# A change to a kernel

A Trainium2 kernel in raw Bass. Each change is traced through the code before it is run; then its result is given, and at the end why.

## The inputs

The reference program's inputs, by name, type and shape:

~~~text
dense_ctx: float32 [2048, 16]
ids: int32 [2048, 27]
tbl_0: float32 [1250, 128]
tbl_1: float32 [1250, 128]
tbl_2: float32 [125000, 128]
tbl_3: float32 [1250, 128]
tbl_4: float32 [1000, 128]
tbl_5: float32 [1000, 128]
tbl_6: float32 [12500, 128]
tbl_7: float32 [1250, 128]
tbl_8: float32 [1000, 128]
tbl_9: float32 [12500, 128]
tbl_10: float32 [1000, 128]
tbl_11: float32 [1000, 128]
tbl_12: float32 [12500, 128]
tbl_13: float32 [1250, 128]
tbl_14: float32 [1250, 128]
tbl_15: float32 [1250, 128]
tbl_16: float32 [12500, 128]
tbl_17: float32 [1000, 128]
tbl_18: float32 [12500, 128]
tbl_19: float32 [12500, 128]
tbl_20: float32 [1000, 128]
tbl_21: float32 [12500, 128]
tbl_22: float32 [1250, 128]
tbl_23: float32 [1000, 128]
tbl_24: float32 [1000, 128]
tbl_25: float32 [1000, 128]
tbl_26: float32 [12500, 128]
W_top1: float32 [367, 512]
b_top1: float32 [512]
W_top2: float32 [512, 256]
b_top2: float32 [256]
W_top3: float32 [256, 1]
~~~

## The kernel

This version passes the check below.

~~~python
import concourse.bass as bass
from concourse import mybir
from contextlib import ExitStack
import numpy as np
P = 128
FEATURES = 27
DIM = 128
DENSE = 16
HALVES = 2
MACRO = HALVES * P
N_ONE_HOT = 9
def feature_order(table_rows):
    smallest = sorted(range(len(table_rows)), key=lambda f: (table_rows[f], f))[:N_ONE_HOT]
    one_hot = sorted(smallest)
    return [f for f in range(len(table_rows)) if f not in one_hot], one_hot
def pair_rows(order):
    rows = []
    for j in range(1, len(order)):
        for i in range(j):
            lo, hi = min(order[i], order[j]), max(order[i], order[j])
            rows.append(hi * (hi - 1) // 2 + lo)
    return rows
def build(nc, dense, ids, ids_t, tables, w1, b1, w2, b2, w3, out):
    f32, f32r, i32 = mybir.dt.float32, mybir.dt.float32r, mybir.dt.int32
    ALU, ACT = mybir.AluOpType, mybir.ActivationFunctionType
    batch = ids.shape[0]
    MACROS = batch // MACRO
    gathered, one_hot = feature_order([t.shape[0] for t in tables])
    NG, NO = len(gathered), len(one_hot)
    CHUNKS = 8
    ROWS_P = tables[one_hot[0]].shape[0] // CHUNKS
    HID1, HID2 = w2.shape
    NI = FEATURES - 1
    BLOCK = 32
    NJ = FEATURES - 1
    QUADS = P // 4
    BANK = 512
    BANKS = 2
    QB = QUADS // BANKS
    PAIRS = FEATURES * NJ // 2
    K1 = PAIRS + DENSE + 1
    KC = -(-K1 // P)
    K_LAST = K1 - (KC - 1) * P
    N1, N2 = HID1 // P, HID2 // P
    XP, OHR = 4, 8
    TB = -(-NG // 4)
    UPM = 2 * TB + NO
    GROUPS = [(k, min(2, NO - k)) for k in range(0, NO, 2)]
    STEPS = [(k, n, c) for k, n in GROUPS for c in range(CHUNKS)]
    OPM = len(STEPS)
    HEAD = OHR
    EARLY = GROUPS[len(GROUPS) // 2][0]
    EARLY = GROUPS[len(GROUPS) // 2][0]
    ACT_PACKS = 19
    STAGES = 4
    EARLY_ROWS = 4 * (TB - 1)
    UNITS = MACROS + 1
    assert OPM % OHR == 0 and QB * NJ <= BANK and QUADS == BLOCK
    ctx = ExitStack()
    with ctx:
        def sb(name, shape, dt=f32):
            return ctx.enter_context(nc.sbuf_tensor(name, shape, dt))
        def sem(name):
            return ctx.enter_context(nc.semaphore(name))
        ident = sb("ident", [P, P])
        first_row = sb("first_row", [P, 1])
        table_hi = [sb(f"table_hi{k}", [P, CHUNKS, DIM], f32r) for k in range(NO)]
        table_lo = [sb(f"table_lo{k}", [P, CHUNKS, DIM], f32r) for k in range(NO)]
        index = [sb(f"index{h}", [P, FEATURES], i32) for h in range(HALVES)]
        rows = [sb(f"rows{h}", [P, NG * DIM]) for h in range(HALVES)]
        id_rows = sb("id_rows", [P, NO, MACRO], i32)
        id_steps = sb("id_steps", [P, NO, MACRO])
        hot = [sb(f"hot{s}", [P, 2, MACRO], f32r) for s in range(OHR)]
        waiting = sb("waiting", [P, NO, P])
        emb = [sb(f"emb{h}", [P, QUADS, 4, FEATURES]) for h in range(HALVES)]
        byj = sb("byj", [P, HALVES, NJ, BLOCK])
        free = [emb[1][:, :, :, :].rearrange("p q s f -> p (q s f)")[:, i * CHUNKS * DIM:(i + 1) * CHUNKS * DIM]
                for i in range(STAGES - 1)]
        free += [byj[:, :, :, :].rearrange("p h j i -> p (h j i)")[:, 0:CHUNKS * DIM]]
        stage = [f.rearrange("p (c d) -> p c d", c=CHUNKS) for f in free]
        feats = sb("feats", [P, HALVES, K1])
        feats_t = sb("feats_t", [P, KC, MACRO])
        w1_sb = sb("w1_sb", [P, KC, HID1])
        w2_sb = sb("w2_sb", [P, N1, HID2])
        b2_sb = sb("b2_sb", [P, N2])
        w3_sb = sb("w3_sb", [P, N2])
        h1 = sb("h1", [P, N1, MACRO])
        h2 = sb("h2", [P, N2, MACRO])
        y_row = sb("y_row", [1, MACRO])
        look = [ctx.enter_context(nc.psum_tensor(f"look{i}", [P, BANK], f32)) for i in range(XP)]
        prod = ctx.enter_context(nc.psum_tensor("prod", [P, BANKS, BANK], f32))
        mlp = [ctx.enter_context(nc.psum_tensor(f"mlp{i}", [P, BANK], f32)) for i in range(2)]
        zeroed = sem("zeroed")
        consts_made = sem("consts_made")
        pads_set = sem("pads_set")
        weights_in = sem("weights_in")
        stage_in = [sem(f"stage_in{s}") for s in range(STAGES)]
        hi_made = sem("hi_made")
        lo_made = sem("lo_made")
        index_in = [sem(f"index_in{h}") for h in range(HALVES)]
        gather_open = sem("gather_open")
        rows_in = [sem(f"rows_in{h}") for h in range(HALVES)]
        last_rows_in = [sem(f"last_rows_in{h}") for h in range(HALVES)]
        ids_in = sem("ids_in")
        steps_made = sem("steps_made")
        hot_made = sem("hot_made")
        hot_used = sem("hot_used")
        turned_rows = sem("turned_rows")
        look_read = sem("look_read")
        joined = sem("joined")
        prod_full = sem("prod_full")
        blocks_turned = sem("blocks_turned")
        pairs_packed = sem("pairs_packed")
        last_packed = sem("last_packed")
        dense_in = sem("dense_in")
        turned_full = sem("turned_full")
        turned_read = sem("turned_read")
        l1_full, l1_read = sem("l1_full"), sem("l1_read")
        l2_full, l2_read = sem("l2_full"), sem("l2_read")
        l3_full, l3_read = sem("l3_full"), sem("l3_read")
        y_out = sem("y_out")
        N_WEIGHTS = KC + 4
        block = ctx.enter_context(nc.Block())
        def is_first(m):
            return isinstance(m, int) and m == 0
        def uses(m):
            return NO + m * UPM
        def rows_at(m, h):
            return 0 if h == 0 else TB if is_last(m) else TB + EARLY
        def table_at(k):
            return TB + k if k < EARLY else 2 * TB + k
        def use_before(m, v):
            if v >= XP:
                return uses(m) + (v - XP + 1)
            if is_first(m):
                return max(k for k in range(NO) if k % XP == v % XP) + 1
            return uses(m - 1) + (max(x for x in range(UPM) if x % XP == v % XP) + 1)
        def is_last(m):
            return isinstance(m, int) and m == MACROS - 1
        def over_macros(engine, body):
            body(0)
            body(1)
            with engine.Fori(2, MACROS - 1) as m:
                body(m)
            body(MACROS - 1)
        @block.sync
        def _(sp):
            def load_index(m, h):
                if not is_first(m):
                    sp.wait_ge(turned_rows, (m - 1) * (2 * TB) + (h + 1) * TB)
                sp.dma_start(index[h][:, :], ids[bass.ds(m * MACRO + h * P, P), :]).then_inc(index_in[h], 16)
            def load_ids(m):
                if not is_first(m):
                    sp.wait_ge(steps_made, m)
                src = ids_t[bass.ds(m, 1), :, :]
                sp.dma_start(id_rows[0:ROWS_P, :, :], src.broadcast_to([ROWS_P, NO, MACRO])).then_inc(ids_in, 16)
            def load_stage(k):
                if k >= STAGES:
                    sp.wait_ge(lo_made, k - STAGES + 1)
                sp.dma_start(stage[k % STAGES][0:ROWS_P, :, :],
                             tables[one_hot[k]].rearrange("(p c) d -> p c d", c=CHUNKS)
                             ).then_inc(stage_in[k % STAGES], 16)
            def load_weights():
                for c in range(KC):
                    n = P if c < KC - 1 else K_LAST - 1
                    sp.dma_start(w1_sb[0:n, c, :], w1[c * P:c * P + n, :]).then_inc(weights_in, 16)
                sp.dma_start(w1_sb[K_LAST - 1:K_LAST, KC - 1, :], b1).then_inc(weights_in, 16)
                sp.dma_start(w2_sb[:, :, :], w2.rearrange("(c p) n -> p c n", p=P)).then_inc(weights_in, 16)
                sp.dma_start(b2_sb[:, :], b2).then_inc(weights_in, 16)
                sp.dma_start(w3_sb[:, :], w3).then_inc(weights_in, 16)
            def store_y(u, start, n):
                sp.wait_ge(l3_read, u)
                sp.dma_start(out[bass.ds(start, n), :].rearrange("b o -> o b"),
                             y_row[0:1, 0:n]).then_inc(y_out, 16)
            def macro(m, ids=True):
                if ids:
                    load_ids(m + 2)
                load_index(m + 1, 0)
                if not isinstance(m, int) or m >= 2:
                    store_y(m - 1, (m - 2) * MACRO, MACRO)
                load_index(m + 1, 1)
            load_index(0, 0)
            load_stage(0)
            load_ids(0)
            load_stage(1)
            load_index(0, 1)
            for k in range(2, NO):
                load_stage(k)
            load_ids(1)
            load_weights()
            macro(0)
            macro(1)
            with sp.Fori(2, MACROS - 2) as m:
                macro(m)
            macro(MACROS - 2, ids=False)
            store_y(MACROS - 2, (MACROS - 3) * MACRO, MACRO)
            store_y(MACROS - 1, (MACROS - 2) * MACRO, MACRO)
            for h in range(HALVES):
                store_y(MACROS + h, (MACROS - 1) * MACRO + h * P, P)
            sp.wait_ge(y_out, 16 * UNITS)
        @block.gpsimd
        def _(pool):
            nc.gpsimd.memset(ident[:, :], 0.0).then_inc(zeroed, 1)
            nc.gpsimd.iota(first_row[:, :], pattern=[[0, 1]], base=0, channel_multiplier=CHUNKS,
                           allow_small_or_imprecise_dtypes=True).then_inc(consts_made, 1)
            pool.wait_ge(zeroed, 1)
            nc.gpsimd.affine_select(out=ident[:, :], in_=ident[:, :], compare_op=ALU.not_equal, fill=1.0,
                                    base=0, pattern=[[-1, P]], channel_multiplier=1).then_inc(consts_made, 1)
            def gather_macro(m):
                for h in range(HALVES):
                    pool.wait_ge(index_in[h], m * 16 + 16)
                    if not is_first(m):
                        pool.wait_ge(turned_rows, (m - 1) * (2 * TB) + (h + 1) * TB)
                    pool.sem_inc(gather_open, 1)
                    for g, f in enumerate(gathered):
                        nc.gpsimd.indirect_dma_start(
                            out=rows[h][:, g * DIM:(g + 1) * DIM], out_offset=None, in_=tables[f],
                            in_offset=bass.IndirectOffsetOnAxis(ap=index[h][:, f:f + 1], axis=0),
                        ).then_inc(rows_in[h] if g < EARLY_ROWS else last_rows_in[h], 16)
            over_macros(pool, gather_macro)
        @block.tensor
        def _(pe):
            pe.wait_ge(consts_made, 2)
            pe.wait_ge(pads_set, 2)
            def open_look(m, v):
                pe.wait_ge(look_read, use_before(m, v))
                return look[v % XP]
            def turn_rows(m, h):
                pe.wait_ge(rows_in[h], (m + 1) * (16 * EARLY_ROWS))
                for t in range(TB):
                    if t == TB - 1:
                        pe.wait_ge(last_rows_in[h], (m + 1) * (16 * (NG - EARLY_ROWS)))
                    bank = open_look(m, rows_at(m, h) + t)
                    for g in range(min(4, NG - 4 * t)):
                        at = (4 * t + g) * DIM
                        last = nc.tensor.transpose(bank[:, g * P:(g + 1) * P], rows[h][:, at:at + DIM], ident[:, :])
                    last.then_inc(turned_rows, 1)
            def look_up(m, open_bank, first_table, last_table):
                for x, (k, n, c) in enumerate(STEPS):
                    if not first_table <= k < last_table:
                        continue
                    if c == 0:
                        bank = [open_bank(k + i) for i in range(n)]
                        if is_first(m):
                            pe.wait_ge(lo_made, k + n)
                    pe.wait_ge(hot_made, m * OPM + (x + 1))
                    for i in range(n):
                        seen = hot[x % OHR][0:ROWS_P, i, :]
                        nc.tensor.matmul(bank[i][:, 0:MACRO], table_hi[k + i][0:ROWS_P, c, :], seen,
                                         start=(c == 0), stop=False)
                        last = nc.tensor.matmul(bank[i][:, 0:MACRO], table_lo[k + i][0:ROWS_P, c, :], seen,
                                                start=False, stop=(c == CHUNKS - 1))
                    last.then_inc(hot_used, 1)
            def first_bank_of(k):
                if k >= XP:
                    pe.wait_ge(look_read, k - XP + 1)
                return look[k % XP]
            def products(m, h):
                if not (is_first(m) and h == 0):
                    pe.wait_ge(blocks_turned, m * 2 + h)
                for q in range(QUADS):
                    bank = prod[:, q // QB, 0:NJ * QB].rearrange("p (j q) -> p j q", q=QB)
                    for s in range(4):
                        last = nc.tensor.matmul(bank[BLOCK * s:BLOCK * s + NI, :, q % QB],
                                                emb[h][:, q, s, 0:NI], emb[h][:, q, s, 1:FEATURES],
                                                start=True, stop=True, tile_position=(0, BLOCK * s))
                last.then_inc(prod_full, 1)
            def turn_feats(u, halves, dense_tiles, first=False):
                pe.wait_ge(pairs_packed, u)
                pe.wait_ge(dense_in, dense_tiles * 16)
                for c in range(KC):
                    if c == 2 and not first:
                        pe.wait_ge(l3_read, u - 1)
                    n = min(P, K1 - c * P)
                    for h in halves:
                        at = (c % 2) * MACRO + h * P
                        last = nc.tensor.transpose(mlp[c // 2][0:n, at:at + P], feats[:, h, c * P:c * P + n], ident[:, :])
                    if c % 2 == 1 or c == KC - 1:
                        last.then_inc(turned_full, 1)
            def layer1(u, lo, hi):
                pe.wait_ge(turned_read, u * 2)
                for n in range(N1):
                    for c in range(KC):
                        k = P if c < KC - 1 else K_LAST
                        last = nc.tensor.matmul(mlp[n // 2][:, (n % 2) * MACRO + lo:(n % 2) * MACRO + hi],
                                                w1_sb[0:k, c, n * P:(n + 1) * P], feats_t[0:k, c, lo:hi],
                                                start=(c == 0), stop=(c == KC - 1))
                    if n % 2 == 1:
                        last.then_inc(l1_full, 1)
            def layer2(u, lo, hi):
                pe.wait_ge(l1_read, u * 2)
                for n in range(N2):
                    for c in range(N1):
                        last = nc.tensor.matmul(mlp[0][:, n * MACRO + lo:n * MACRO + hi],
                                                w2_sb[:, c, n * P:(n + 1) * P], h1[:, c, lo:hi],
                                                start=(c == 0), stop=(c == N1 - 1))
                last.then_inc(l2_full, 1)
            def layer3(u, lo, hi):
                pe.wait_ge(l2_read, u)
                for c in range(N2):
                    last = nc.tensor.matmul(mlp[1][0:1, lo:hi], w3_sb[:, c:c + 1], h2[:, c, lo:hi],
                                            start=(c == 0), stop=(c == N2 - 1))
                last.then_inc(l3_full, 1)
            def last_half(h):
                u, lo, hi = MACROS + h, h * P, (h + 1) * P
                if h == HALVES - 1:
                    pe.wait_ge(last_packed, 1)
                turn_feats(u, [h], MACROS)
                layer1(u, lo, hi)
                layer2(u, lo, hi)
                layer3(u, lo, hi)
            def macro(m):
                first, last = is_first(m), is_last(m)
                turn_rows(m, 0)
                if not isinstance(m, int) or m >= 2:
                    layer3(m - 1, 0, MACRO)
                pe.wait_ge(look_read, uses(m) + TB)
                products(m, 0)
                if not first:
                    turn_feats(m, range(HALVES), m, isinstance(m, int) and m == 1)
                if not last:
                    look_up(m + 1, lambda k: open_look(m, table_at(k)), 0, EARLY)
                if not first:
                    if isinstance(m, int):
                        pe.wait_ge(weights_in, 16 * N_WEIGHTS)
                    layer1(m, 0, MACRO)
                if not last:
                    turn_rows(m, 1)
                    look_up(m + 1, lambda k: open_look(m, table_at(k)), EARLY, NO)
                if not first:
                    layer2(m, 0, MACRO)
                if last:
                    layer3(m, 0, MACRO)
                    last_half(0)
                    turn_rows(m, 1)
                pe.wait_ge(look_read, uses(m) + (rows_at(m, 1) + TB))
                pe.wait_ge(joined, m + 1)
                products(m, 1)
            look_up(0, first_bank_of, 0, NO)
            over_macros(pe, macro)
            last_half(1)
        def pack(copy, halves, j):
            at = j * (j - 1) // 2
            return copy(feats[:, halves[0]:halves[1], at:at + j], byj[:, halves[0]:halves[1], j - 1, 0:j])
        @block.scalar
        def _(act):
            def load_dense(m):
                if not is_first(m):
                    act.wait_ge(turned_full, m * 2)
                act.dma_start(feats[:, :, PAIRS:PAIRS + DENSE],
                              dense[bass.ds(m * MACRO, MACRO), :].rearrange("(h p) e -> p h e", p=P)
                              ).then_inc(dense_in, 16)
            def round_tables(k, n):
                for t in range(k, k + n):
                    act.wait_ge(stage_in[t % STAGES], 16 * (t // STAGES + 1))
                    nc.scalar.copy(table_hi[t][0:ROWS_P, :, :], stage[t % STAGES][0:ROWS_P, :, :]).then_inc(hi_made, 1)
            def copy_turned(m, h):
                for t in range(TB):
                    n = min(4, NG - 4 * t)
                    act.wait_ge(turned_rows, m * (2 * TB) + (h * TB + t + 1))
                    nc.scalar.copy(emb[h][:, :, :, 4 * t:4 * t + n].rearrange("p q s f -> p f s q"),
                                   look[(rows_at(m, h) + t) % XP][:, 0:n * P].rearrange("p (f s q) -> p f s q", s=4, q=QUADS)
                                   ).then_inc(look_read, 1)
            def copy_looked_up(m, bank_of, first_table, last_table):
                if first_table == 0 and not is_first(m):
                    act.wait_ge(joined, m)
                for g, (k, n) in enumerate(GROUPS):
                    if not first_table <= k < last_table:
                        continue
                    if is_first(m) and g + 1 < len(GROUPS):
                        round_tables(*GROUPS[g + 1])
                    act.wait_ge(hot_used, m * OPM + (g + 1) * CHUNKS)
                    for i in range(k, k + n):
                        bank = look[bank_of(i) % XP]
                        nc.scalar.copy(emb[0][:, :, :, NG + i].rearrange("p q s -> p s q"),
                                       bank[:, 0:P].rearrange("p (s q) -> p s q", s=4))
                        nc.scalar.copy(waiting[:, i, :], bank[:, P:MACRO]).then_inc(look_read, 1)
            def relu1(u, lo, hi):
                for i in range(2):
                    act.wait_ge(l1_full, u * 2 + (i - 1))
                    nc.scalar.activation(h1[:, 2 * i:2 * i + 2, lo:hi],
                                         mlp[i][:, :].rearrange("p (n b) -> p n b", n=2)[:, :, lo:hi],
                                         ACT.Relu).then_inc(l1_read, 1)
            def relu2(u, lo, hi):
                act.wait_ge(l2_full, u)
                for n in range(N2):
                    done = nc.scalar.activation(h2[:, n, lo:hi], mlp[0][:, n * MACRO + lo:n * MACRO + hi], ACT.Relu,
                                                bias=b2_sb[:, n:n + 1])
                done.then_inc(l2_read, 1)
            def macro(m):
                first, last = is_first(m), is_last(m)
                copy_turned(m, 0)
                if not first:
                    load_dense(m)
                if not last:
                    copy_looked_up(m + 1, table_at, 0, EARLY)
                if not first:
                    relu1(m, 0, MACRO)
                if not last:
                    copy_turned(m, 1)
                    copy_looked_up(m + 1, table_at, EARLY, NO)
                if not first:
                    if isinstance(m, int):
                        act.wait_ge(weights_in, 16 * N_WEIGHTS)
                    relu2(m, 0, MACRO)
                if last:
                    relu1(MACROS, 0, P)
                    relu2(MACROS, 0, P)
                    copy_turned(m, 1)
            load_dense(0)
            round_tables(*GROUPS[0])
            copy_looked_up(0, lambda k: k, 0, NO)
            over_macros(act, macro)
            act.wait_ge(blocks_turned, MACROS * 2)
            for j in range(ACT_PACKS, NJ + 1):
                done = pack(nc.scalar.copy, (1, 2), j)
            done.then_inc(last_packed, 1)
            relu1(UNITS, P, MACRO)
            relu2(UNITS, P, MACRO)
        @block.vector
        def _(dve):
            nc.vector.memset(prod[:, :, :], 0.0).then_inc(pads_set, 1)
            nc.vector.memset(feats[:, :, K1 - 1:K1], 1.0).then_inc(pads_set, 1)
            dve.wait_ge(consts_made, 2)
            def make_steps(m):
                dve.wait_ge(ids_in, m * 16 + 16)
                if not is_first(m):
                    dve.wait_ge(hot_made, m * OPM)
                nc.vector.tensor_scalar(id_steps[0:ROWS_P, :, :], id_rows[0:ROWS_P, :, :],
                                        first_row[0:ROWS_P, 0:1], None, ALU.subtract).then_inc(steps_made, 1)
                dve.wait_ge(steps_made, m + 1)
            def make_rest(k, n):
                for t in range(k, k + n):
                    dve.wait_ge(hi_made, t + 1)
                    nc.vector.tensor_tensor(table_lo[t][0:ROWS_P, :, :], stage[t % STAGES][0:ROWS_P, :, :],
                                            table_hi[t][0:ROWS_P, :, :].bitcast(f32),
                                            ALU.subtract).then_inc(lo_made, 1)
            def make_hot(m, first_step, last_step):
                for x in range(first_step, last_step):
                    k, n, c = STEPS[x]
                    if is_first(m) and c == 0:
                        make_rest(k, n)
                    if not (is_first(m) and x < OHR):
                        dve.wait_ge(hot_used, m * OPM + (x - OHR + 1))
                    nc.vector.tensor_scalar(hot[x % OHR][0:ROWS_P, 0:n, :], id_steps[0:ROWS_P, k:k + n, :],
                                            float(c), None, ALU.is_equal).then_inc(hot_made, 1)
            def copy_feats_t(u, lo, hi):
                dve.wait_ge(turned_full, u * 2 - 1)
                nc.vector.tensor_copy(feats_t[:, 0:2, lo:hi],
                                      mlp[0][:, :].rearrange("p (c b) -> p c b", c=2)[:, :, lo:hi]).then_inc(turned_read, 1)
                dve.wait_ge(turned_full, u * 2)
                nc.vector.tensor_copy(feats_t[0:K_LAST, 2, lo:hi], mlp[1][0:K_LAST, lo:hi]).then_inc(turned_read, 1)
            def turn_blocks(m, h):
                dve.wait_ge(prod_full, m * 2 + (h + 1))
                if h == 0 and not is_first(m):
                    dve.wait_ge(pairs_packed, m)
                nc.vector.transpose(byj[:, h, :, :],
                                    prod[:, :, 0:NJ * QB].rearrange("p b (j q) -> p j b q", q=QB)
                                    ).then_inc(blocks_turned, 1)
            def pack_pairs(tiles, halves, end):
                dve.wait_ge(blocks_turned, tiles)
                for j in range(1, end):
                    done = pack(nc.vector.tensor_copy, halves, j)
                done.then_inc(pairs_packed, 1)
            def join_waiting(m):
                dve.wait_ge(look_read, uses(m))
                if not is_first(m):
                    dve.wait_ge(prod_full, m * 2)
                nc.vector.tensor_copy(emb[1][:, :, :, NG:FEATURES].rearrange("p q s f -> p f s q"),
                                      waiting[:, :, :].rearrange("p f (s q) -> p f s q", s=4)).then_inc(joined, 1)
            def copy_y(u, lo, hi, first=False):
                if not first:
                    dve.wait_ge(y_out, u * 16 - 16)
                dve.wait_ge(l3_full, u)
                nc.vector.tensor_copy(y_row[0:1, 0:hi - lo], mlp[1][0:1, lo:hi]).then_inc(l3_read, 1)
            def macro(m, steps=True):
                if not is_first(m):
                    turn_blocks(m - 1, 1)
                    pack_pairs(m * 2, (0, 2), NJ + 1)
                if not isinstance(m, int) or m >= 2:
                    copy_y(m - 1, 0, MACRO, isinstance(m, int) and m == 2)
                join_waiting(m)
                turn_blocks(m, 0)
                if not is_first(m):
                    copy_feats_t(m, 0, MACRO)
                if not is_last(m):
                    make_hot(m + 1, HEAD, OPM)
                if steps:
                    make_steps(m + 2)
                    make_hot(m + 2, 0, HEAD)
            make_steps(0)
            make_hot(0, 0, OPM)
            make_steps(1)
            make_hot(1, 0, HEAD)
            for m in range(3):
                macro(m)
            with dve.Fori(3, MACROS - 2) as m:
                macro(m)
            macro(MACROS - 2, steps=False)
            macro(MACROS - 1, steps=False)
            pack_pairs(MACROS * 2 - 1, (0, 1), NJ + 1)
            copy_y(MACROS - 1, 0, MACRO)
            copy_feats_t(MACROS, 0, P)
            copy_y(MACROS, 0, P)
            turn_blocks(MACROS - 1, 1)
            pack_pairs(MACROS * 2, (1, 2), ACT_PACKS)
            copy_feats_t(UNITS, P, MACRO)
            copy_y(UNITS, P, MACRO)
def kernel(**inputs):
    import concourse.bacc as bacc
    from concourse.bass_utils import run_bass_kernel_spmd
    nc = bacc.Bacc("TRN2", target_bir_lowering=False, num_devices=1)
    arrays = {}
    def give(name, array):
        array = np.ascontiguousarray(array)
        arrays[f"in_{name}"] = array
        return nc.dram_tensor(f"in_{name}", array.shape, mybir.dt.from_np(array.dtype), kind="ExternalInput").ap()
    tables = [np.asarray(inputs[f"tbl_{f}"]) for f in range(FEATURES)]
    gathered, one_hot = feature_order([t.shape[0] for t in tables])
    w1 = np.asarray(inputs["W_top1"])
    pairs = FEATURES * (FEATURES - 1) // 2
    rows = pair_rows(gathered + one_hot) + list(range(pairs, w1.shape[0]))
    ids = np.asarray(inputs["ids"])
    out = nc.dram_tensor("out_0", (ids.shape[0], 1), mybir.dt.float32, kind="ExternalOutput").ap()
    build(nc, give("dense", inputs["dense_ctx"]), give("ids", ids), give("ids_t", ids[:, one_hot].reshape(-1, MACRO, len(one_hot)).transpose(0, 2, 1)),
          [give(f"tbl_{f}", t) for f, t in enumerate(tables)],
          give("w1", w1[rows]), give("b1", np.asarray(inputs["b_top1"]).reshape(1, -1)),
          give("w2", inputs["W_top2"]), give("b2", np.asarray(inputs["b_top2"]).reshape(-1, P).T),
          give("w3", np.asarray(inputs["W_top3"]).reshape(-1, P).T), out)
    return run_bass_kernel_spmd(nc, [arrays], core_ids=[0]).results[0]["out_0"]
~~~

## The check

Each version is built for the chip and then run in the instruction-level simulator with its race detector on. The run must end, and the outputs must be finite and agree with the reference within bounds. A version can fail by a data race, a semaphore race, a deadlock, NaN or inf, wrong values, a read of memory that it has not written, or a refusal by the build. The simulator fills memory that was never written with NaN and refuses most reads of bytes that still belong to an earlier tile.

## Change 1, to the kernel above

~~~diff
--- before.py
+++ after.py
@@ -45,7 +45,7 @@
     XP, OHR = 4, 8
     TB = -(-NG // 4)
     UPM = 2 * TB + NO
-    GROUPS = [(k, min(2, NO - k)) for k in range(0, NO, 2)]
+    GROUPS = ([(0, 1)] if NO % 2 else []) + [(k, 2) for k in range(NO % 2, NO, 2)]
     STEPS = [(k, n, c) for k, n in GROUPS for c in range(CHUNKS)]
     OPM = len(STEPS)
     HEAD = OHR
@@ -54,7 +54,7 @@
     ACT_PACKS = 19
     STAGES = 4
     EARLY_ROWS = 4 * (TB - 1)
-    UNITS = MACROS + 1
+    N_IDS = 2
     assert OPM % OHR == 0 and QB * NJ <= BANK and QUADS == BLOCK
     ctx = ExitStack()
     with ctx:
@@ -90,6 +90,7 @@
         look = [ctx.enter_context(nc.psum_tensor(f"look{i}", [P, BANK], f32)) for i in range(XP)]
         prod = ctx.enter_context(nc.psum_tensor("prod", [P, BANKS, BANK], f32))
         mlp = [ctx.enter_context(nc.psum_tensor(f"mlp{i}", [P, BANK], f32)) for i in range(2)]
+        half_banks = [[mlp[1], mlp[0]], [look[0], look[1]]]
         zeroed = sem("zeroed")
         consts_made = sem("consts_made")
         pads_set = sem("pads_set")
@@ -137,23 +138,25 @@
             return uses(m - 1) + (max(x for x in range(UPM) if x % XP == v % XP) + 1)
         def is_last(m):
             return isinstance(m, int) and m == MACROS - 1
-        def over_macros(engine, body):
+        def over_macros(engine, body, last_body=None):
             body(0)
             body(1)
             with engine.Fori(2, MACROS - 1) as m:
                 body(m)
-            body(MACROS - 1)
+            (last_body or body)(MACROS - 1)
         @block.sync
         def _(sp):
             def load_index(m, h):
                 if not is_first(m):
                     sp.wait_ge(turned_rows, (m - 1) * (2 * TB) + (h + 1) * TB)
                 sp.dma_start(index[h][:, :], ids[bass.ds(m * MACRO + h * P, P), :]).then_inc(index_in[h], 16)
+            def load_first_ids(first, last):
+                sp.dma_start(id_rows[0:ROWS_P, first:last, :],
+                             ids_t[0:1, first:last, :].broadcast_to([ROWS_P, last - first, MACRO])).then_inc(ids_in, 16)
             def load_ids(m):
-                if not is_first(m):
-                    sp.wait_ge(steps_made, m)
-                src = ids_t[bass.ds(m, 1), :, :]
-                sp.dma_start(id_rows[0:ROWS_P, :, :], src.broadcast_to([ROWS_P, NO, MACRO])).then_inc(ids_in, 16)
+                sp.wait_ge(steps_made, m + (N_IDS - 1))
+                sp.dma_start(id_rows[0:ROWS_P, :, :],
+                             ids_t[bass.ds(m, 1), :, :].broadcast_to([ROWS_P, NO, MACRO])).then_inc(ids_in, 16)
             def load_stage(k):
                 if k >= STAGES:
                     sp.wait_ge(lo_made, k - STAGES + 1)
@@ -168,21 +171,22 @@
                 sp.dma_start(w2_sb[:, :, :], w2.rearrange("(c p) n -> p c n", p=P)).then_inc(weights_in, 16)
                 sp.dma_start(b2_sb[:, :], b2).then_inc(weights_in, 16)
                 sp.dma_start(w3_sb[:, :], w3).then_inc(weights_in, 16)
-            def store_y(u, start, n):
-                sp.wait_ge(l3_read, u)
-                sp.dma_start(out[bass.ds(start, n), :].rearrange("b o -> o b"),
-                             y_row[0:1, 0:n]).then_inc(y_out, 16)
+            def store_y(u, halves=0):
+                sp.wait_ge(l3_read, u + halves)
+                sp.dma_start(out[bass.ds((u - 1) * MACRO, MACRO), :].rearrange("b o -> o b"),
+                             y_row[0:1, :]).then_inc(y_out, 16)
             def macro(m, ids=True):
                 if ids:
                     load_ids(m + 2)
                 load_index(m + 1, 0)
                 if not isinstance(m, int) or m >= 2:
-                    store_y(m - 1, (m - 2) * MACRO, MACRO)
+                    store_y(m - 1)
                 load_index(m + 1, 1)
             load_index(0, 0)
             load_stage(0)
-            load_ids(0)
+            load_first_ids(0, GROUPS[0][1])
             load_stage(1)
+            load_first_ids(GROUPS[0][1], NO)
             load_index(0, 1)
             for k in range(2, NO):
                 load_stage(k)
@@ -193,11 +197,10 @@
             with sp.Fori(2, MACROS - 2) as m:
                 macro(m)
             macro(MACROS - 2, ids=False)
-            store_y(MACROS - 2, (MACROS - 3) * MACRO, MACRO)
-            store_y(MACROS - 1, (MACROS - 2) * MACRO, MACRO)
-            for h in range(HALVES):
-                store_y(MACROS + h, (MACROS - 1) * MACRO + h * P, P)
-            sp.wait_ge(y_out, 16 * UNITS)
+            store_y(MACROS - 2)
+            store_y(MACROS - 1)
+            store_y(MACROS, halves=1)
+            sp.wait_ge(y_out, 16 * MACROS)
         @block.gpsimd
         def _(pool):
             nc.gpsimd.memset(ident[:, :], 0.0).then_inc(zeroed, 1)
@@ -265,80 +268,117 @@
                                                 emb[h][:, q, s, 0:NI], emb[h][:, q, s, 1:FEATURES],
                                                 start=True, stop=True, tile_position=(0, BLOCK * s))
                 last.then_inc(prod_full, 1)
-            def turn_feats(u, halves, dense_tiles, first=False):
+            def turn_chunk(c, h, bank, at):
+                n = min(P, K1 - c * P)
+                return nc.tensor.transpose(bank[0:n, at:at + P], feats[:, h, c * P:c * P + n], ident[:, :])
+            def unit1(bank, at, n, lo, hi):
+                for c in range(KC):
+                    k = P if c < KC - 1 else K_LAST
+                    done = nc.tensor.matmul(bank[:, at:at + hi - lo], w1_sb[0:k, c, n * P:(n + 1) * P],
+                                            feats_t[0:k, c, lo:hi], start=(c == 0), stop=(c == KC - 1))
+                return done
+            def unit2(bank, at, n, lo, hi):
+                for c in range(N1):
+                    done = nc.tensor.matmul(bank[:, at:at + hi - lo], w2_sb[:, c, n * P:(n + 1) * P],
+                                            h1[:, c, lo:hi], start=(c == 0), stop=(c == N1 - 1))
+                return done
+            def unit3(bank, lo, hi):
+                for c in range(N2):
+                    done = nc.tensor.matmul(bank[0:1, 0:hi - lo], w3_sb[:, c:c + 1], h2[:, c, lo:hi],
+                                            start=(c == 0), stop=(c == N2 - 1))
+                return done
+            def turn_feats(u, first=False):
                 pe.wait_ge(pairs_packed, u)
-                pe.wait_ge(dense_in, dense_tiles * 16)
+                pe.wait_ge(dense_in, u * 16)
                 for c in range(KC):
                     if c == 2 and not first:
                         pe.wait_ge(l3_read, u - 1)
-                    n = min(P, K1 - c * P)
-                    for h in halves:
-                        at = (c % 2) * MACRO + h * P
-                        last = nc.tensor.transpose(mlp[c // 2][0:n, at:at + P], feats[:, h, c * P:c * P + n], ident[:, :])
+                    for h in range(HALVES):
+                        last = turn_chunk(c, h, mlp[c // 2], (c % 2) * MACRO + h * P)
                     if c % 2 == 1 or c == KC - 1:
                         last.then_inc(turned_full, 1)
-            def layer1(u, lo, hi):
+            def layer1(u):
                 pe.wait_ge(turned_read, u * 2)
                 for n in range(N1):
-                    for c in range(KC):
-                        k = P if c < KC - 1 else K_LAST
-                        last = nc.tensor.matmul(mlp[n // 2][:, (n % 2) * MACRO + lo:(n % 2) * MACRO + hi],
-                                                w1_sb[0:k, c, n * P:(n + 1) * P], feats_t[0:k, c, lo:hi],
-                                                start=(c == 0), stop=(c == KC - 1))
+                    last = unit1(mlp[n // 2], (n % 2) * MACRO, n, 0, MACRO)
                     if n % 2 == 1:
                         last.then_inc(l1_full, 1)
-            def layer2(u, lo, hi):
+            def layer2(u):
                 pe.wait_ge(l1_read, u * 2)
                 for n in range(N2):
-                    for c in range(N1):
-                        last = nc.tensor.matmul(mlp[0][:, n * MACRO + lo:n * MACRO + hi],
-                                                w2_sb[:, c, n * P:(n + 1) * P], h1[:, c, lo:hi],
-                                                start=(c == 0), stop=(c == N1 - 1))
+                    last = unit2(mlp[0], n * MACRO, n, 0, MACRO)
                 last.then_inc(l2_full, 1)
-            def layer3(u, lo, hi):
+            def layer3(u):
                 pe.wait_ge(l2_read, u)
-                for c in range(N2):
-                    last = nc.tensor.matmul(mlp[1][0:1, lo:hi], w3_sb[:, c:c + 1], h2[:, c, lo:hi],
-                                            start=(c == 0), stop=(c == N2 - 1))
-                last.then_inc(l3_full, 1)
-            def last_half(h):
-                u, lo, hi = MACROS + h, h * P, (h + 1) * P
-                if h == HALVES - 1:
+                unit3(mlp[1], 0, MACRO).then_inc(l3_full, 1)
+            def turn_half(h):
+                pe.wait_ge(pairs_packed, MACROS + h)
+                if h == 1:
                     pe.wait_ge(last_packed, 1)
-                turn_feats(u, [h], MACROS)
-                layer1(u, lo, hi)
-                layer2(u, lo, hi)
-                layer3(u, lo, hi)
+                pe.wait_ge(dense_in, MACROS * 16)
+                for c in range(KC):
+                    last = turn_chunk(c, h, half_banks[h][0], c * P)
+                last.then_inc(turned_full, 1)
+            def layer1_half(h):
+                pe.wait_ge(turned_read, (MACROS - 1) * 2 + (h + 1))
+                for n in range(N1):
+                    last = unit1(half_banks[h][1], n * P, n, h * P, (h + 1) * P)
+                last.then_inc(l1_full, 1)
+            def layer2_half(h):
+                pe.wait_ge(l1_read, (MACROS - 1) * 2 + (h + 1))
+                for n in range(N2):
+                    last = unit2(half_banks[h][0], n * P, n, h * P, (h + 1) * P)
+                last.then_inc(l2_full, 1)
+            def layer3_half(h):
+                pe.wait_ge(l2_read, MACROS + h)
+                unit3(half_banks[h][1], h * P, (h + 1) * P).then_inc(l3_full, 1)
+            def open_tile1(m):
+                pe.wait_ge(look_read, uses(m) + (rows_at(m, 1) + TB))
+                pe.wait_ge(joined, m + 1)
             def macro(m):
-                first, last = is_first(m), is_last(m)
+                first = is_first(m)
                 turn_rows(m, 0)
                 if not isinstance(m, int) or m >= 2:
-                    layer3(m - 1, 0, MACRO)
+                    layer3(m - 1)
                 pe.wait_ge(look_read, uses(m) + TB)
                 products(m, 0)
                 if not first:
-                    turn_feats(m, range(HALVES), m, isinstance(m, int) and m == 1)
-                if not last:
-                    look_up(m + 1, lambda k: open_look(m, table_at(k)), 0, EARLY)
+                    turn_feats(m, isinstance(m, int) and m == 1)
+                look_up(m + 1, lambda k: open_look(m, table_at(k)), 0, EARLY)
                 if not first:
                     if isinstance(m, int):
                         pe.wait_ge(weights_in, 16 * N_WEIGHTS)
-                    layer1(m, 0, MACRO)
-                if not last:
-                    turn_rows(m, 1)
-                    look_up(m + 1, lambda k: open_look(m, table_at(k)), EARLY, NO)
-                if not first:
-                    layer2(m, 0, MACRO)
-                if last:
-                    layer3(m, 0, MACRO)
-                    last_half(0)
-                    turn_rows(m, 1)
-                pe.wait_ge(look_read, uses(m) + (rows_at(m, 1) + TB))
-                pe.wait_ge(joined, m + 1)
+                    layer1(m)
+                turn_rows(m, 1)
+                if not first:
+                    layer2(m)
+                look_up(m + 1, lambda k: open_look(m, table_at(k)), EARLY, NO)
+                open_tile1(m)
                 products(m, 1)
+            def last_macro(m):
+                turn_rows(m, 0)
+                layer3(m - 1)
+                pe.wait_ge(look_read, uses(m) + TB)
+                products(m, 0)
+                turn_feats(m)
+                layer1(m)
+                turn_rows(m, 1)
+                layer2(m)
+                turn_half(0)
+                open_tile1(m)
+                products(m, 1)
+                pe.wait_ge(turned_read, (MACROS - 1) * 2 + 1)
+                layer3(m)
+                layer1_half(0)
+                turn_half(1)
+                layer1_half(1)
+                pe.wait_ge(l3_read, m)
+                layer2_half(0)
+                layer2_half(1)
+                layer3_half(0)
+                layer3_half(1)
             look_up(0, first_bank_of, 0, NO)
-            over_macros(pe, macro)
-            last_half(1)
+            over_macros(pe, macro, last_macro)
         def pack(copy, halves, j):
             at = j * (j - 1) // 2
             return copy(feats[:, halves[0]:halves[1], at:at + j], byj[:, halves[0]:halves[1], j - 1, 0:j])
@@ -367,68 +407,82 @@
                 for g, (k, n) in enumerate(GROUPS):
                     if not first_table <= k < last_table:
                         continue
-                    if is_first(m) and g + 1 < len(GROUPS):
-                        round_tables(*GROUPS[g + 1])
+                    if is_first(m) and g + 2 < len(GROUPS):
+                        round_tables(*GROUPS[g + 2])
                     act.wait_ge(hot_used, m * OPM + (g + 1) * CHUNKS)
                     for i in range(k, k + n):
                         bank = look[bank_of(i) % XP]
                         nc.scalar.copy(emb[0][:, :, :, NG + i].rearrange("p q s -> p s q"),
                                        bank[:, 0:P].rearrange("p (s q) -> p s q", s=4))
                         nc.scalar.copy(waiting[:, i, :], bank[:, P:MACRO]).then_inc(look_read, 1)
-            def relu1(u, lo, hi):
+            def relu1(u):
                 for i in range(2):
                     act.wait_ge(l1_full, u * 2 + (i - 1))
-                    nc.scalar.activation(h1[:, 2 * i:2 * i + 2, lo:hi],
-                                         mlp[i][:, :].rearrange("p (n b) -> p n b", n=2)[:, :, lo:hi],
-                                         ACT.Relu).then_inc(l1_read, 1)
-            def relu2(u, lo, hi):
+                    nc.scalar.activation(h1[:, 2 * i:2 * i + 2, :].rearrange("p n b -> p (n b)"),
+                                         mlp[i][:, :], ACT.Relu).then_inc(l1_read, 1)
+            def relu2(u):
                 act.wait_ge(l2_full, u)
                 for n in range(N2):
-                    done = nc.scalar.activation(h2[:, n, lo:hi], mlp[0][:, n * MACRO + lo:n * MACRO + hi], ACT.Relu,
+                    done = nc.scalar.activation(h2[:, n, :], mlp[0][:, n * MACRO:(n + 1) * MACRO], ACT.Relu,
                                                 bias=b2_sb[:, n:n + 1])
                 done.then_inc(l2_read, 1)
+            def relu1_half(h):
+                act.wait_ge(l1_full, (MACROS - 1) * 2 + (h + 1))
+                nc.scalar.activation(h1[:, :, h * P:(h + 1) * P],
+                                     half_banks[h][1][:, 0:N1 * P].rearrange("p (n b) -> p n b", n=N1),
+                                     ACT.Relu).then_inc(l1_read, 1)
+            def relu2_half(h):
+                act.wait_ge(l2_full, MACROS + h)
+                for n in range(N2):
+                    done = nc.scalar.activation(h2[:, n, h * P:(h + 1) * P], half_banks[h][0][:, n * P:(n + 1) * P],
+                                                ACT.Relu, bias=b2_sb[:, n:n + 1])
+                done.then_inc(l2_read, 1)
             def macro(m):
-                first, last = is_first(m), is_last(m)
+                first = is_first(m)
                 copy_turned(m, 0)
                 if not first:
                     load_dense(m)
-                if not last:
-                    copy_looked_up(m + 1, table_at, 0, EARLY)
-                if not first:
-                    relu1(m, 0, MACRO)
-                if not last:
-                    copy_turned(m, 1)
-                    copy_looked_up(m + 1, table_at, EARLY, NO)
+                copy_looked_up(m + 1, table_at, 0, EARLY)
+                if not first:
+                    relu1(m)
+                copy_turned(m, 1)
                 if not first:
                     if isinstance(m, int):
                         act.wait_ge(weights_in, 16 * N_WEIGHTS)
-                    relu2(m, 0, MACRO)
-                if last:
-                    relu1(MACROS, 0, P)
-                    relu2(MACROS, 0, P)
-                    copy_turned(m, 1)
+                    relu2(m)
+                copy_looked_up(m + 1, table_at, EARLY, NO)
+            def last_macro(m):
+                copy_turned(m, 0)
+                load_dense(m)
+                relu1(m)
+                copy_turned(m, 1)
+                relu2(m)
+                act.wait_ge(blocks_turned, MACROS * 2)
+                for j in range(ACT_PACKS, NJ + 1):
+                    done = pack(nc.scalar.copy, (1, 2), j)
+                done.then_inc(last_packed, 1)
+                relu1_half(0)
+                relu1_half(1)
+                relu2_half(0)
+                relu2_half(1)
             load_dense(0)
-            round_tables(*GROUPS[0])
+            for group in GROUPS[:2]:
+                round_tables(*group)
             copy_looked_up(0, lambda k: k, 0, NO)
-            over_macros(act, macro)
-            act.wait_ge(blocks_turned, MACROS * 2)
-            for j in range(ACT_PACKS, NJ + 1):
-                done = pack(nc.scalar.copy, (1, 2), j)
-            done.then_inc(last_packed, 1)
-            relu1(UNITS, P, MACRO)
-            relu2(UNITS, P, MACRO)
+            over_macros(act, macro, last_macro)
         @block.vector
         def _(dve):
             nc.vector.memset(prod[:, :, :], 0.0).then_inc(pads_set, 1)
             nc.vector.memset(feats[:, :, K1 - 1:K1], 1.0).then_inc(pads_set, 1)
             dve.wait_ge(consts_made, 2)
-            def make_steps(m):
-                dve.wait_ge(ids_in, m * 16 + 16)
+            def make_steps(m, first_table=0, last_table=NO, part=0):
+                dve.wait_ge(ids_in, (m + part) * 16 + 16 if is_first(m) else m * 16 + 16 * N_IDS)
                 if not is_first(m):
                     dve.wait_ge(hot_made, m * OPM)
-                nc.vector.tensor_scalar(id_steps[0:ROWS_P, :, :], id_rows[0:ROWS_P, :, :],
+                nc.vector.tensor_scalar(id_steps[0:ROWS_P, first_table:last_table, :],
+                                        id_rows[0:ROWS_P, first_table:last_table, :],
                                         first_row[0:ROWS_P, 0:1], None, ALU.subtract).then_inc(steps_made, 1)
-                dve.wait_ge(steps_made, m + 1)
+                dve.wait_ge(steps_made, part + 1 if is_first(m) else m + N_IDS)
             def make_rest(k, n):
                 for t in range(k, k + n):
                     dve.wait_ge(hi_made, t + 1)
@@ -440,16 +494,26 @@
                     k, n, c = STEPS[x]
                     if is_first(m) and c == 0:
                         make_rest(k, n)
+                        if k == 0:
+                            make_steps(0, 0, n, 0)
+                        elif k == GROUPS[1][0]:
+                            make_steps(0, k, NO, 1)
                     if not (is_first(m) and x < OHR):
                         dve.wait_ge(hot_used, m * OPM + (x - OHR + 1))
                     nc.vector.tensor_scalar(hot[x % OHR][0:ROWS_P, 0:n, :], id_steps[0:ROWS_P, k:k + n, :],
                                             float(c), None, ALU.is_equal).then_inc(hot_made, 1)
-            def copy_feats_t(u, lo, hi):
+            def copy_feats_t(u):
                 dve.wait_ge(turned_full, u * 2 - 1)
-                nc.vector.tensor_copy(feats_t[:, 0:2, lo:hi],
-                                      mlp[0][:, :].rearrange("p (c b) -> p c b", c=2)[:, :, lo:hi]).then_inc(turned_read, 1)
+                nc.vector.tensor_copy(feats_t[:, 0:2, :].rearrange("p c b -> p (c b)"), mlp[0][:, :]).then_inc(turned_read, 1)
                 dve.wait_ge(turned_full, u * 2)
-                nc.vector.tensor_copy(feats_t[0:K_LAST, 2, lo:hi], mlp[1][0:K_LAST, lo:hi]).then_inc(turned_read, 1)
+                nc.vector.tensor_copy(feats_t[0:K_LAST, 2, :], mlp[1][0:K_LAST, 0:MACRO]).then_inc(turned_read, 1)
+            def copy_half(h):
+                dve.wait_ge(turned_full, (MACROS - 1) * 2 + (h + 1))
+                bank = half_banks[h][0]
+                nc.vector.tensor_copy(feats_t[:, 0:2, h * P:(h + 1) * P],
+                                      bank[:, 0:2 * P].rearrange("p (c b) -> p c b", c=2))
+                nc.vector.tensor_copy(feats_t[0:K_LAST, 2, h * P:(h + 1) * P],
+                                      bank[0:K_LAST, 2 * P:3 * P]).then_inc(turned_read, 1)
             def turn_blocks(m, h):
                 dve.wait_ge(prod_full, m * 2 + (h + 1))
                 if h == 0 and not is_first(m):
@@ -468,27 +532,32 @@
                     dve.wait_ge(prod_full, m * 2)
                 nc.vector.tensor_copy(emb[1][:, :, :, NG:FEATURES].rearrange("p q s f -> p f s q"),
                                       waiting[:, :, :].rearrange("p f (s q) -> p f s q", s=4)).then_inc(joined, 1)
-            def copy_y(u, lo, hi, first=False):
+            def copy_y(u, first=False):
                 if not first:
                     dve.wait_ge(y_out, u * 16 - 16)
                 dve.wait_ge(l3_full, u)
-                nc.vector.tensor_copy(y_row[0:1, 0:hi - lo], mlp[1][0:1, lo:hi]).then_inc(l3_read, 1)
-            def macro(m, steps=True):
+                nc.vector.tensor_copy(y_row[0:1, :], mlp[1][0:1, 0:MACRO]).then_inc(l3_read, 1)
+            def copy_half_y(h):
+                dve.wait_ge(l3_full, MACROS + h)
+                if h == 0:
+                    dve.wait_ge(y_out, (MACROS - 1) * 16)
+                nc.vector.tensor_copy(y_row[0:1, h * P:(h + 1) * P], half_banks[h][1][0:1, 0:P]).then_inc(l3_read, 1)
+            def tile_starts(m):
                 if not is_first(m):
                     turn_blocks(m - 1, 1)
                     pack_pairs(m * 2, (0, 2), NJ + 1)
                 if not isinstance(m, int) or m >= 2:
-                    copy_y(m - 1, 0, MACRO, isinstance(m, int) and m == 2)
+                    copy_y(m - 1, isinstance(m, int) and m == 2)
                 join_waiting(m)
+                if not is_first(m):
+                    copy_feats_t(m)
                 turn_blocks(m, 0)
-                if not is_first(m):
-                    copy_feats_t(m, 0, MACRO)
-                if not is_last(m):
-                    make_hot(m + 1, HEAD, OPM)
+            def macro(m, steps=True):
+                tile_starts(m)
+                make_hot(m + 1, HEAD, OPM)
                 if steps:
                     make_steps(m + 2)
                     make_hot(m + 2, 0, HEAD)
-            make_steps(0)
             make_hot(0, 0, OPM)
             make_steps(1)
             make_hot(1, 0, HEAD)
@@ -497,15 +566,15 @@
             with dve.Fori(3, MACROS - 2) as m:
                 macro(m)
             macro(MACROS - 2, steps=False)
-            macro(MACROS - 1, steps=False)
+            tile_starts(MACROS - 1)
             pack_pairs(MACROS * 2 - 1, (0, 1), NJ + 1)
-            copy_y(MACROS - 1, 0, MACRO)
-            copy_feats_t(MACROS, 0, P)
-            copy_y(MACROS, 0, P)
+            copy_half(0)
             turn_blocks(MACROS - 1, 1)
             pack_pairs(MACROS * 2, (1, 2), ACT_PACKS)
-            copy_feats_t(UNITS, P, MACRO)
-            copy_y(UNITS, P, MACRO)
+            copy_y(MACROS - 1)
+            copy_half(1)
+            copy_half_y(0)
+            copy_half_y(1)
 def kernel(**inputs):
     import concourse.bacc as bacc
     from concourse.bass_utils import run_bass_kernel_spmd
~~~

### Trace

1. The hunks in order.
 - `GROUPS` puts the odd table first: (0,1),(1,2),(3,2),(5,2),(7,2). `N_IDS = 2` replaces `UNITS`.
 - `half_banks` names mlp[1], mlp[0], look[0] and look[1].
 - `over_macros` takes a last body.
 - SP: the first ids load splits in two DMAs, both on `ids_in`. `load_ids` waits for a higher `steps_made`. `store_y` stores one whole row per macro, with `y_out` totalling 16·MACROS.
 - PE: unit helpers, `turn_half`, `layer1_half` to `layer3_half`, and a separate `last_macro`. `layer2` moves before the late look-up.
 - ACT: rounding runs two groups ahead, `relu1`/`relu2` are flattened, half forms are added, and `relu2` moves earlier.
 - DVE: `make_steps` takes parts and is called inside `make_hot`; `copy_half` and `copy_half_y` are new; `copy_feats_t` moves before `turn_blocks(m,0)`.

2. Constants: NO=9, NG=18, TB=5, UPM=19. STEPS holds 5·8=40 entries, so OPM=40 and 40%8=0. EARLY=GROUPS[2][0]=3. Bank uses per macro are 0..4 (rows 0), 5..7 (tables 0..2), 8..12 (rows 1, `TB + EARLY`=8) and 13..18 (tables 3..8, `2 * TB + k`). These are contiguous, and PE and ACT walk them in the same order. A pair such as (1,2) or (3,4) takes distinct banks modulo 4. The renumbering holds.

3. Does rounding two groups ahead block at start-up? ACT first rounds tables 0,1,2 from slots 0..2. At g=0 it rounds 3 and 4. Table 4 needs `load_stage(4)`, which waits `lo_made`≥1; DVE's `make_rest(0,1)` supplies that after `hi_made` 1. At g=1, tables 5 and 6 need `lo_made` 2 and 3, made at x=8 once `hot_used`≥1, which PE reaches without ACT's copies. At g=2, tables 7 and 8 need 4 and 5, made at x=16 once `hot_used`≥9. PE's `first_bank_of(4)` needs `look_read` 1 (g=0), and `first_bank_of(6)` needs 3 (g=1). No cycle appears.

4. Who fills `id_steps` for macro 0 before it is read? At x=0, `make_steps(0, 0, n, 0)` writes column 0, then waits `steps_made`≥1. At x=8, `make_steps(0, k, NO, 1)` writes columns 1..8 and waits 2. Group (1,2) reads columns 1 and 2 after that. `make_steps(1)` waits `ids_in` 48 and `steps_made` 3. `load_ids(1)` waits `steps_made`≥2, so `id_rows` is free before it is overwritten. The totals agree.

5. What satisfies the wait on part 0? SP issues `load_first_ids(0, GROUPS[0][1])`, `load_stage(1)` and `load_first_ids(GROUPS[0][1], NO)` with no wait between them. Both ids DMAs end in `.then_inc(ids_in, 16)`. DVE waits `ids_in`≥16 for part 0 and then reads `id_rows[:,0:1,:]`. Both DMAs can be in flight together. The Trainium skill's DMA page says a DMA's semaphore counts up to sixteen separately finishing engines, with an HWDGE sequencer immediately posting the share of unused engines. It warns that two in-flight DMAs on one semaphore can fill an intermediate threshold before the earlier one has landed. Sharing the SP queue does not close this: that page says completion is not FIFO per issuing engine.

6. Is some other wait ordering the second issue behind DVE's wait? `load_stage(1)` has k<STAGES, so it waits for nothing. `load_index(0,0)` and `load_stage(0)` have no waits either. DVE reaches its `ids_in` wait only after `hi_made`≥1, which needs stage 0's load, so the second ids DMA may well be running by then. Nothing closes this: part 0's threshold 16 can be met by increments of the wrong DMA. The 32 wait for part 1 is a full total and is sound.

7. Do other waits share that pattern? `weights_in` is waited at its full total. `rows_in` and `last_rows_in` are separate, each waited at a macro's total, with the next macro's gathers held by `turned_rows`. `stage_in` is per slot and `index_in` per half. The base's second ids load waited on `steps_made` 1. The new first pair is the only partial wait over two outstanding DMAs.

8. Steady macro order. PE runs layer1, turn_rows 1, layer2, late look-up; ACT runs relu1, copy_turned 1, relu2, late copies. Use 12 needs use 8 read, which copy_turned supplies after relu1, and relu1 needs only layer1. On DVE, `copy_feats_t(m)` needs `turned_full` 2m, which follows `products(m,0)` and `pairs_packed` m; neither needs `turn_blocks(m,0)`. `products(m,1)` waits `blocks_turned` 2m+1, issued afterwards. No deadlock.

9. Last macro, with m=MACROS-1. `turn_half(0)` writes mlp[1] columns 0..383 after `layer2` waited `l1_read` 2m, so relu1 has left the bank. It waits `pairs_packed` MACROS, raised by DVE before `copy_half(0)`. `layer3(m)` overwrites mlp[1] only after `turned_read` 2m+1. `layer1_half(0)` fills mlp[0] after `l2_read` m. `turn_half(1)` uses look[0] after `open_tile1` waited for all ten row reads. `layer2_half(0)` rewrites mlp[1] after `l3_read` m, and `layer2_half(1)` rewrites look[0] after `layer1_half(1)` waited `turned_read` 2m+2. The layer3 halves write mlp[0] and look[1] after the matching `l1_read`. No bank has two users.

10. Counts at the end. `turned_full`, `l1_full` and `turned_read` rise by one per half: 2m+1, 2m+2. `l2_full`, `l2_read` and `l3_full` reach MACROS, MACROS+1. `store_y(MACROS, halves=1)` waits MACROS+1, and `copy_half_y(0)` waits `y_out` 16·(MACROS-1). ACT's wait on `blocks_turned` 2·MACROS comes after relu2(m), so it does not hold PE's `layer3(m)`. The feats overwrites follow `turned_full` 2m.

11. Operands: half 0 of `feats_t`, `h1` and `h2` is rewritten only after PE's earlier readers, through the increments of later PE work. `bank[:, 0:2 * P]` and `[0:K_LAST, 2*P:3*P]` are written by `turn_half`. Vector and Scalar instructions each take at most one PSUM input. Flattened slices are contiguous.

12. Everything but the ids split closes. The `ids_in`≥16 wait in part 0, with two unordered DMAs incrementing it, is the earliest fault and occurs at start-up. A semaphore race is forecast. The doubt is whether the detector treats two DMAs of one queue as ordered.

Verdict before the run: it fails with a semaphore race (chance of passing: 20 in 100).

### Result

The version failed with a semaphore race.

~~~text
SemaphoreRace: DVE (I-3270) waits for semaphore $117 ids_in >= 16, which can be met by SP (I-54) (incremented it to 16) and also by SP (I-56) (incremented it to 32): on hardware the wait may pass after either.
~~~

## Trying a fix

Step 5 found this fault: DVE's part 0 wait, `ids_in` >= 16, can be met by SP (I-54) or SP (I-56), the two `load_first_ids` DMAs. Part 0 needs its own semaphore; `ids_in` then rises once per later load and every threshold on it becomes a full total.

~~~diff
--- before.py
+++ after.py
@@ -103,4 +103,5 @@
         rows_in = [sem(f"rows_in{h}") for h in range(HALVES)]
         last_rows_in = [sem(f"last_rows_in{h}") for h in range(HALVES)]
+        first_ids_in = sem("first_ids_in")
         ids_in = sem("ids_in")
         steps_made = sem("steps_made")
@@ -151,7 +152,7 @@
                     sp.wait_ge(turned_rows, (m - 1) * (2 * TB) + (h + 1) * TB)
                 sp.dma_start(index[h][:, :], ids[bass.ds(m * MACRO + h * P, P), :]).then_inc(index_in[h], 16)
-            def load_first_ids(first, last):
+            def load_first_ids(first, last, done):
                 sp.dma_start(id_rows[0:ROWS_P, first:last, :],
-                             ids_t[0:1, first:last, :].broadcast_to([ROWS_P, last - first, MACRO])).then_inc(ids_in, 16)
+                             ids_t[0:1, first:last, :].broadcast_to([ROWS_P, last - first, MACRO])).then_inc(done, 16)
             def load_ids(m):
                 sp.wait_ge(steps_made, m + (N_IDS - 1))
@@ -185,7 +186,7 @@
             load_index(0, 0)
             load_stage(0)
-            load_first_ids(0, GROUPS[0][1])
+            load_first_ids(0, GROUPS[0][1], first_ids_in)
             load_stage(1)
-            load_first_ids(GROUPS[0][1], NO)
+            load_first_ids(GROUPS[0][1], NO, ids_in)
             load_index(0, 1)
             for k in range(2, NO):
@@ -477,5 +478,5 @@
             dve.wait_ge(consts_made, 2)
             def make_steps(m, first_table=0, last_table=NO, part=0):
-                dve.wait_ge(ids_in, (m + part) * 16 + 16 if is_first(m) else m * 16 + 16 * N_IDS)
+                dve.wait_ge(first_ids_in if is_first(m) and part == 0 else ids_in, m * 16 + 16)
                 if not is_first(m):
                     dve.wait_ge(hot_made, m * OPM)
~~~

Part 0 waits for `first_ids_in` 16, which only its own DMA raises. Part 1 waits for `ids_in` 16 and macro m for 16m+16; each later load is held by `steps_made`, whose counts still include both parts. One semaphore more is a small cost. The main risk is a second fault in the reordered last macro that the start-up race hid, though its bank and count orderings close when recounted. Chance of passing: 85 in 100.

The patched version passed the check.

The run confirms that the semaphore race is gone and that no second fault shows in the simulator; the patched version was not run on a chip. The patch cures the fault: each of the two first waits has one DMA behind it. It gives up no overlap and no part of the change, at the price of one semaphore. The reordered last macro passed only as part of the whole.

## Why change 1 failed

The deciding rule is in the Trainium skill's DMA page: with two DMAs in flight on one semaphore, a threshold below their full total does not show that the earlier one has landed. Before the change, one DMA loaded all of macro 0's ids, and the next load on `ids_in` was held by `steps_made` >= 1, after DVE had read them.

A chip could be harmed: DVE may read table 0's ids before they land. The skill page reports stale reads from this pattern on trn2; for this kernel it was not run.

The trace in hindsight. The forecast of the failure was right, by the right cause. Steps 5 and 6 decided it and hold. Step 3 has two false conditions: `make_rest` stands before the `hot_used` wait of its step, so at x=8 it needs no `hot_used` at all, and at x=16 only the 8 that x=15 waited for, not 9. Its conclusion that no cycle appears still holds. Step 12's doubt, that the detector might treat two DMAs of one queue as ordered, is settled for these two: it does not take their increments of `ids_in` as ordered. Steps 8 to 11 on the loop order and the last macro are not tested by this message, but the patched version keeps those lines and passed in the simulator.

To carry over. When one load is split into two DMAs so that a consumer can start on the first part, check that the partial wait has its own semaphore, or that the second DMA is issued only after that wait or after the first DMA has completed: with both in flight on one semaphore, only the full total shows that the data landed.
